# Rescheduling the early second layer norm and the weight quantisation steps across the engines: a separate x2 staging buffer, a slot predicate, and reordered slot bodies and tails

A Trainium2 kernel in raw Bass, reviewed for correctness before it was run.

## The reference

~~~python
import numpy as np
import jax
import jax.numpy as jnp
def _softmax(x, axis=-1):
    return jax.nn.softmax(x, axis=axis)
def _gelu(x):
    return jax.nn.gelu(x, approximate=True)
def _silu(x):
    return jax.nn.silu(x)
def _sigmoid(x):
    return jax.nn.sigmoid(x)
def _layernorm(x, axis=-1, eps=1e-05):
    m = jnp.mean(x, axis=axis, keepdims=True)
    v = jnp.var(x, axis=axis, keepdims=True)
    return (x - m) / jnp.sqrt(v + eps)
def _scatter_add(tgt, idx, src, axis=0):
    return tgt.at[idx].add(src)
def _segment_sum(src, seg, n):
    return jax.ops.segment_sum(src, seg, n)
kernel_name = 'mk_xattn_ffn_d1_seqx_r4_6b01bd'
def setup_inputs(seed: int=0):
    np.random.seed(seed)
    _w = jnp.asarray
    def _rec_inputs():
        import jax
        import jax.numpy as jnp
        _rk = jax.random.key(seed)
        x = -0.0005207 + 1.001 * jax.random.normal(jax.random.fold_in(_rk, 1), (16, 128, 512), jnp.float32)
        _lenS = 128 - jax.random.randint(jax.random.fold_in(_rk, 7), (16,), 0, max(1, 128 // 4) + 1, jnp.int32)
        _lenS2 = 128 - jax.random.randint(jax.random.fold_in(_rk, 8), (16,), 0, max(1, 128 // 4) + 1, jnp.int32)
        _ctx_2048P = jax.random.normal(jax.random.fold_in(_rk, 11), (16, 16, 512), jnp.float32)
        _ctx_2048c = jax.random.dirichlet(jax.random.fold_in(_rk, 511), 0.3 * jnp.ones((16,), jnp.float32), (16, 128))
        _ctx_2048t = jnp.einsum('bsk,bkd->bsd', _ctx_2048c, _ctx_2048P)
        _ctx_2048t = _ctx_2048t * jax.lax.rsqrt(jnp.mean(jnp.square(_ctx_2048t)) + 1e-12) * 0.953939
        ctx_2048 = -0.000514642 + 1.00011 * (_ctx_2048t + 0.3 * jax.random.normal(jax.random.fold_in(_rk, 611), (16, 128, 512), jnp.float32))
        return (x, ctx_2048)
    x, ctx_2048 = _rec_inputs()
    def _L0_xattn_setup():
        import jax, jax.numpy as jnp
        import numpy as np
        from math import sqrt
        key = jax.random.key(seed)
        kq, kk, kv = jax.random.split(key, 3)
        B, D, N = (8, 128, 512)
        Q = jax.random.normal(kq, (B, D, N), dtype=jnp.float32)
        K = jax.random.normal(kk, (B, D, N), dtype=jnp.float32)
        V = jax.random.normal(kv, (B, D, N), dtype=jnp.float32)
        return {'Q': Q, 'K': K, 'V': V}
    _L0_xattn_all = _L0_xattn_setup()
    _L0_xattn_in = {k: v for k, v in _L0_xattn_all.items() if k in ()}
    del _L0_xattn_all
    def _L0_ffn_setup():
        import jax, jax.numpy as jnp
        import numpy as np
        GROUP_SIZE = 64
        def ternary_quant(w_fp32, g=GROUP_SIZE):
            w = w_fp32.astype(jnp.bfloat16)
            w_g = w.reshape(-1, g)
            scale = jnp.clip(jnp.mean(jnp.abs(w_g), axis=-1, keepdims=True), 1e-08, None)
            q = jnp.clip(jnp.round(w_g / scale), -1, 1)
            w_hat = (q * scale).reshape(w.shape)
            return w + jax.lax.stop_gradient(w_hat - w)
        def rms_norm(x):
            eps = jnp.finfo(x.dtype).eps.astype(jnp.float32)
            xf = x.astype(jnp.float32)
            inv = jax.lax.rsqrt(jnp.mean(xf * xf, axis=-1, keepdims=True) + eps)
            return (xf * inv).astype(x.dtype)
        key = jax.random.key(seed)
        k1, k2, k3 = jax.random.split(key, 3)
        B, S, D = (2, 512, 512)
        H = 4 * D
        x = jax.random.normal(k1, (B, S, D), dtype=jnp.float32).astype(jnp.bfloat16)
        w_gate_up = jax.random.normal(k2, (2 * H, D), dtype=jnp.float32) * 0.02
        w_proj = jax.random.normal(k3, (D, H), dtype=jnp.float32) * 0.02
        return {'x': x, 'w_gate_up': w_gate_up, 'w_proj': w_proj}
    _L0_ffn_all = _L0_ffn_setup()
    _L0_ffn_in = {k: v for k, v in _L0_ffn_all.items() if k in ('w_gate_up', 'w_proj')}
    del _L0_ffn_all
    return {'x': x, 'ctx_2048': ctx_2048, 'L0_ffn_w_gate_up': _L0_ffn_in['w_gate_up'], 'L0_ffn_w_proj': _L0_ffn_in['w_proj']}
def reference(x, ctx_2048, L0_ffn_w_gate_up, L0_ffn_w_proj):
    import jax
    import jax.numpy as jnp
    def _L0_xattn_ref(Q, K, V):
        import jax, jax.numpy as jnp
        import numpy as np
        from math import sqrt
        dk = Q.shape[1]
        x = jnp.einsum('bdn,bdm->bnm', Q, K) / sqrt(dk)
        score = jax.nn.sigmoid(x)
        out = jnp.einsum('bvn,bnm->bvm', V, score)
        return out
    def _L0_ffn_ref(x, w_gate_up, w_proj):
        import jax, jax.numpy as jnp
        import numpy as np
        GROUP_SIZE = 64
        def ternary_quant(w_fp32, g=GROUP_SIZE):
            w = w_fp32.astype(jnp.bfloat16)
            w_g = w.reshape(-1, g)
            scale = jnp.clip(jnp.mean(jnp.abs(w_g), axis=-1, keepdims=True), 1e-08, None)
            q = jnp.clip(jnp.round(w_g / scale), -1, 1)
            w_hat = (q * scale).reshape(w.shape)
            return w + jax.lax.stop_gradient(w_hat - w)
        def rms_norm(x):
            eps = jnp.finfo(x.dtype).eps.astype(jnp.float32)
            xf = x.astype(jnp.float32)
            inv = jax.lax.rsqrt(jnp.mean(xf * xf, axis=-1, keepdims=True) + eps)
            return (xf * inv).astype(x.dtype)
        wq_gu = ternary_quant(w_gate_up)
        gu = jnp.einsum('bsd,hd->bsh', x, wq_gu)
        gate, up = jnp.split(gu, 2, axis=-1)
        h = jax.nn.silu(gate) * up
        hn = rms_norm(h)
        wq_p = ternary_quant(w_proj)
        return jnp.einsum('bsh,dh->bsd', hn, wq_p)
    x = x + _L0_xattn_ref(_layernorm(x, axis=-1), ctx_2048, ctx_2048)
    x = x + _L0_ffn_ref(_layernorm(x, axis=-1), L0_ffn_w_gate_up, L0_ffn_w_proj)
    return x
_drawn_inputs = setup_inputs
def setup_inputs(seed=0):
    import zlib
    import numpy as np
    out = dict(_drawn_inputs(seed))
    spreads = {}
    factors = {}
    for name, (base, spread) in spreads.items():
        noise = np.random.default_rng([zlib.crc32(name.encode()), seed]).standard_normal(out[name].shape)
        drawn = base * np.exp(spread * noise) if base else spread * noise
        out[name] = jnp.asarray(drawn.astype(out[name].dtype))
    for name, factor in factors.items():
        out[name] = (out[name] * factor).astype(out[name].dtype)
    return out
~~~

## The kernel before

This version passed the check below.

~~~python
from contextlib import ExitStack
import concourse.bass as bass
from concourse import mybir
F32 = mybir.dt.float32
F32R = mybir.dt.float32r
F16 = mybir.dt.float16
BF16 = mybir.dt.bfloat16
U32 = mybir.dt.uint32
ALU = mybir.AluOpType
ACT = mybir.ActivationFunctionType
AX = mybir.AxisListType
P = 128
GROUP = 64
X_SCALE = 2048.0
BF16_1E8 = 1.0011717677116394e-08
LN_EPS = 1e-5
RMS_EPS = 2.0 ** -23
def wait(engine, semaphore, value):
    if isinstance(value, int) and value <= 0:
        return
    engine.wait_ge(semaphore, value)
def alone(engine, semaphore, value, made, count):
    engine.wait_ge(made, count)
    wait(engine, semaphore, value)
def row(tensor, i):
    if isinstance(i, int):
        return tensor[:, i, :]
    return tensor[:, bass.ds(i, 1), :].rearrange("p a n -> p (a n)")
def xattn_ffn(nc, x, ctx, w_gate_up, w_proj, out):
    B, S, D = x.shape
    H = w_proj.shape[1]
    KD = D // P
    HC = H // P
    TILES = B
    TPB = 4
    BLOCKS = TILES // TPB
    TOK = TPB * P
    W_COLS = 2 * D
    GPS = W_COLS // GROUP
    GU_STEPS = 2 * H // P // 2
    PER_J = 4
    NJ = HC // PER_J
    LAST = B - 1
    LN2_AT = B - TPB
    assert S == P and D == 512 and H == 4 * D and GU_STEPS == B
    with ExitStack() as stack:
        def sb(name, shape, dt, at=stack):
            return at.enter_context(nc.sbuf_tensor(name, shape, dt))
        def psum(name, shape, dt):
            return stack.enter_context(nc.psum_tensor(name, shape, dt))
        def sem(name):
            return stack.enter_context(nc.semaphore(name))
        X1 = sb("X1", [P, TILES, D], F32)
        WT = sb("WT", [P, 2 * H // P, D], BF16)
        x2T = sb("x2T", [P, 2 * TPB, 2 * D], F16)
        normed = [sb(f"normed{i}", [P, D], F32) for i in range(2)]
        x2_parts = sb("x2_parts", [P, 2, D], F16)
        w_in = [sb(f"w_in{i}", [P, W_COLS], BF16) for i in range(2)]
        w_abs = sb("w_abs", [P, W_COLS], BF16)
        w_q = sb("w_q", [P, W_COLS], BF16)
        scale_b = sb("scale_b", [P, W_COLS], BF16)
        half_b = sb("half_b", [P, W_COLS], BF16)
        w_sum = sb("w_sum", [P, GPS], F32)
        w_scale = sb("w_scale", [P, GPS], BF16)
        ident = sb("ident", [P, P], F32)
        ident16 = sb("ident16", [P, P], F16)
        identb = sb("identb", [P, P], BF16)
        ones = sb("ones", [P, 1], F32)
        neg_half = sb("neg_half", [P, TPB], F32)
        stats = sb("stats", [P, 6], F32)
        mean_var = [sb(f"mean_var{i}", [P, 2], F32) for i in range(2)]
        var_eps = [sb(f"var_eps{i}", [P, 1], F32) for i in range(2)]
        rstd = [sb(f"rstd{i}", [P, 1], F32) for i in range(2)]
        stats2 = sb("stats2", [P, 6], F32)
        mean_var2 = sb("mean_var2", [P, 2], F32)
        var_eps2 = sb("var_eps2", [P, 1], F32)
        rstd2 = sb("rstd2", [P, 1], F32)
        mean_sq = sb("mean_sq", [P, TPB], F32)
        inv_rms = sb("inv_rms", [P, TPB], F32)
        with ExitStack() as phase1:
            C = [sb(f"C{i}", [P, D], F32, phase1) for i in range(2)]
            scores = [sb(f"scores{i}", [P, KD, D], F32, phase1) for i in range(2)]
            VT = [sb(f"VT{i}", [P, D], F32, phase1) for i in range(2)]
            q_hi = [sb(f"q_hi{i}", [P, D], F32R, phase1) for i in range(2)]
            q_lo = [sb(f"q_lo{i}", [P, D], F32R, phase1) for i in range(2)]
            k_hi = [sb(f"k_hi{i}", [P, D], F32R, phase1) for i in range(2)]
            k_lo = [sb(f"k_lo{i}", [P, D], F32R, phase1) for i in range(2)]
        with ExitStack() as phase2:
            h_hi = sb("h_hi", [P, HC, TOK], F32R, phase2)
            h_lo = sb("h_lo", [P, HC, TOK], F32R, phase2)
            WpT = sb("WpT", [P, HC, D], F32R, phase2)
            silu = [sb(f"silu{i}", [P, TOK], F32, phase2) for i in range(2)]
            h = [sb(f"h{i}", [P, TOK], F32, phase2) for i in range(2)]
            h_sq = sb("h_sq", [P, TOK], F32, phase2)
            sq_acc = sb("sq_acc", [P, TOK], F32, phase2)
        pair = [psum(f"pair{i}", [P, 2, D], F32) for i in range(2)]
        acc = [psum(f"acc{i}", [P, D], F32) for i in range(2)]
        w_bank = psum("w_bank", [P, 2 * D], BF16)
        x_bank = psum("x_bank", [P, 2 * D], F16)
        attn_out, vt_bank = acc
        ss_bank = w_bank[:, 0:2 * TPB].bitcast(F32)
        x_in = [sem(f"x_in{i}") for i in range(2)]
        ctx_in = [sem(f"ctx_in{i}") for i in range(2)]
        wt_in = [sem(f"wt_in{i}") for i in range(2)]
        out_done = sem("out_done")
        ident_made, consts_made, idents_cast = sem("ident_made"), sem("consts_made"), sem("idents_cast")
        s_stats, var_ready, rstd_ready, q_ready = sem("s_stats"), sem("var_ready"), sem("rstd_ready"), sem("q_ready")
        kh_ready, qh_ready, kl_ready, ql_ready = sem("kh_ready"), sem("qh_ready"), sem("kl_ready"), sem("ql_ready")
        vt_done, vt_ready = sem("vt_done"), sem("vt_ready")
        qk_done, sig_ready, av_done, res_ready = sem("qk_done"), sem("sig_ready"), sem("av_done"), sem("res_ready")
        wsum_ready, wscale_ready, wabs_ready, wb_ready, w_step, w_quant = (
            sem("wsum_ready"), sem("wscale_ready"), sem("wabs_ready"), sem("wb_ready"), sem("w_step"), sem("w_quant"))
        wt_done, wt_ready = sem("wt_done"), sem("wt_ready")
        s_stats2, var2_ready, rstd2_ready, x2_ready = sem("s_stats2"), sem("var2_ready"), sem("rstd2_ready"), sem("x2_ready")
        x2h_ready, x2l_ready, xt_done, xt_ready = sem("x2h_ready"), sem("x2l_ready"), sem("xt_done"), sem("xt_ready")
        gate_done, up_done, silu_ready, h_ready = sem("gate_done"), sem("up_done"), sem("silu_ready"), sem("h_ready")
        hh_ready, hl_ready, sq_ready, acc_ready = sem("hh_ready"), sem("hl_ready"), sem("sq_ready"), sem("acc_ready")
        ss_done, ms_ready, inv_ready = sem("ss_done"), sem("ms_ready"), sem("inv_ready")
        proj_done, out_ready = sem("proj_done"), sem("out_ready")
        FREE = 2
        def batch(dram, b):
            if isinstance(b, int):
                return dram[b]
            return dram[bass.ds(b, 1)].rearrange("a s d -> (a s) d")
        wg_rows = w_gate_up.rearrange("(n t p) d -> n p t d", t=2, p=P)
        wp_rows = w_proj.rearrange("(j p) (f c) -> f j p c", p=P, c=W_COLS)
        WP_STEPS = wp_rows.shape[0] * wp_rows.shape[1]
        STEPS = GU_STEPS + WP_STEPS
        block = stack.enter_context(nc.Block())
        @block.sync
        def _(sp):
            def load(b, p):
                if not isinstance(b, int) or b >= 2:
                    sp.wait_ge(var_ready, b - 1)
                sp.dma_start(row(X1, b), batch(x, b)).then_inc(x_in[p], 16)
                if not isinstance(b, int) or b >= 2:
                    sp.wait_ge(kl_ready, b - 1)
                    sp.wait_ge(vt_done, b - 1)
                sp.dma_start(C[p][:, :], batch(ctx, b)).then_inc(ctx_in[p], 16)
            load(0, 0)
            load(1, 1)
            with sp.Fori(1, B // 2) as i:
                for p in range(2):
                    load(i * 2 + p, p)
            with sp.Fori(0, TILES) as t:
                sp.wait_ge(out_ready, t + 1)
                sp.dma_start(batch(out, t), row(X1, t)).then_inc(out_done, 16)
            sp.wait_ge(out_done, 16 * TILES)
        @block.gpsimd
        def _(pool):
            def load_w(n, p):
                wait(pool, w_quant, n - 1)
                src = wg_rows[n] if isinstance(n, int) else wg_rows[bass.ds(n, 1)].rearrange("a p t d -> (a p) t d")
                pool.dma_start(w_in[p][:, :].rearrange("p (t d) -> p t d", t=2), src).then_inc(wt_in[p], 16)
            def load_wp(j, f):
                wait(pool, w_quant, j * 2 + (GU_STEPS + f - 1))
                src = wp_rows[f, j] if isinstance(j, int) else wp_rows[f, bass.ds(j, 1)].rearrange("a p c -> (a p) c")
                pool.dma_start(w_in[f][:, :], src).then_inc(wt_in[f], 16)
            def rstd_of(b, p):
                pool.wait_ge(var_ready, b + 1)
                nc.gpsimd.tensor_tensor(rstd[p][:, :], var_eps[p][:, :], neg_half[:, 0:1], ALU.pow).then_inc(rstd_ready, 1)
            def low_parts(b, p):
                wait(pool, qk_done, 2 * (b - 1))
                pool.wait_ge(kh_ready, b + 1)
                nc.gpsimd.tensor_tensor(k_lo[p][:, :], C[p][:, :], k_hi[p][:, :].bitcast(F32),
                                        ALU.subtract).then_inc(kl_ready, 1)
                pool.wait_ge(qh_ready, b + 1)
                nc.gpsimd.tensor_tensor(q_lo[p][:, :], normed[p][:, :], q_hi[p][:, :].bitcast(F32),
                                        ALU.subtract).then_inc(ql_ready, 1)
            def rstd2_of(t):
                pool.wait_ge(var2_ready, t + 1)
                nc.gpsimd.tensor_tensor(rstd2[:, :], var_eps2[:, :], neg_half[:, 0:1], ALU.pow).then_inc(rstd2_ready, 1)
            def x2_low(t, p):
                pool.wait_ge(x2h_ready, t + 1)
                nc.gpsimd.tensor_tensor(x2_parts[:, 1, :], normed[p][:, :], x2_parts[:, 0, :],
                                        ALU.subtract).then_inc(x2l_ready, 1)
            load_w(0, 0)
            load_w(1, 1)
            nc.gpsimd.memset(ident[:, :], 0.0).then_inc(ident_made, 1)
            pool.wait_ge(ident_made, 1)
            nc.gpsimd.affine_select(out=ident[:, :], in_=ident[:, :], compare_op=ALU.not_equal, fill=1.0, base=0,
                                    pattern=[[-1, P]], channel_multiplier=1).then_inc(ident_made, 1)
            pool.wait_ge(consts_made, 2)
            rstd_of(0, 0)
            low_parts(0, 0)
            rstd_of(1, 1)
            def slot(b, p):
                if not isinstance(b, int) or b + 1 <= LAST:
                    low_parts(b + 1, 1 - p)
                if not isinstance(b, int) or b + 2 <= LAST:
                    rstd_of(b + 2, p)
                if isinstance(b, int) and b >= LN2_AT:
                    rstd2_of(b - LN2_AT)
                    x2_low(b - LN2_AT, p)
                if not isinstance(b, int) or b + 2 < GU_STEPS:
                    load_w(b + 2, p)
                else:
                    load_wp(0, p)
            slot(0, 0)
            slot(1, 1)
            with pool.Fori(1, LN2_AT // 2) as i:
                slot(i * 2, 0)
                slot(i * 2 + 1, 1)
            for b in range(LN2_AT, B):
                slot(b, b % 2)
            load_wp(1, 0)
            def ffn_block(b):
                first = isinstance(b, int) and b == 0
                last = isinstance(b, int) and b == BLOCKS - 1
                alone(pool, ss_done, b, consts_made, 2)
                nc.gpsimd.memset(sq_acc[:, :], 0.0).then_inc(acc_ready, 1)
                def chunks(j, odd=False, even=False):
                    for cc in range(PER_J):
                        g = b * HC + j * PER_J + cc
                        if first:
                            pool.wait_ge(hh_ready, g + 1)
                            nc.gpsimd.tensor_tensor(row(h_lo, j * PER_J + cc), h[cc % 2][:, :],
                                                    row(h_hi, j * PER_J + cc).bitcast(F32),
                                                    ALU.subtract).then_inc(hl_ready, 1)
                        pool.wait_ge(sq_ready, g + 1)
                        pool.wait_ge(acc_ready, g + b + 1)
                        nc.gpsimd.tensor_tensor(sq_acc[:, :], sq_acc[:, :], h_sq[:, :], ALU.add).then_inc(acc_ready, 1)
                        if cc == 0 and not last:
                            rstd2_of((b + 1) * TPB + j)
                        if cc == 1 and not last:
                            x2_low((b + 1) * TPB + j, 0)
                        if cc == 2 and odd:
                            load_wp(j + 1, 1)
                        if cc == 3 and even:
                            load_wp(j + 2, 0)
                if first:
                    with pool.Fori(0, NJ - 2) as j:
                        chunks(j, True, True)
                    chunks(NJ - 2, True)
                    chunks(NJ - 1)
                else:
                    with pool.Fori(0, NJ) as j:
                        chunks(j)
                pool.wait_ge(ms_ready, b + 1)
                nc.gpsimd.tensor_tensor(inv_rms[:, :], mean_sq[:, :], neg_half[:, :], ALU.pow).then_inc(inv_ready, 1)
            ffn_block(0)
            with pool.Fori(1, BLOCKS - 1) as b:
                ffn_block(b)
            ffn_block(BLOCKS - 1)
        @block.scalar
        def _(act):
            def kq_high(b, p, landed):
                wait(act, qk_done, 2 * (b - 1))
                act.wait_ge(ctx_in[p], landed)
                nc.scalar.activation(k_hi[p][:, :], C[p][:, :], ACT.Copy).then_inc(kh_ready, 1)
                act.wait_ge(q_ready, b + 1)
                nc.scalar.activation(q_hi[p][:, :], normed[p][:, :], ACT.Copy).then_inc(qh_ready, 1)
            def spread_scales(n):
                act.wait_ge(wscale_ready, n + 1)
                wait(act, w_step, n * 4 - 2)
                s = w_scale[:, :].unsqueeze(2).broadcast_to([P, GPS, GROUP])
                nc.scalar.activation(half_b[:, :].rearrange("p (g e) -> p g e", e=GROUP), s, ACT.Copy,
                                     scale=0.5).then_inc(wb_ready, 1)
                nc.scalar.activation(scale_b[:, :].rearrange("p (g e) -> p g e", e=GROUP), s,
                                     ACT.Copy).then_inc(wb_ready, 1)
            def wt_out(n):
                act.wait_ge(wt_done, n + 1)
                dst = WT[:, bass.ds(n * 2, 2), :] if not isinstance(n, int) else WT[:, 2 * n:2 * n + 2, :]
                nc.scalar.activation(dst.rearrange("p a n -> p (a n)"), w_bank[:, :], ACT.Copy).then_inc(wt_ready, 1)
            def x2_high(t, p):
                act.wait_ge(x2_ready, t + 1)
                wait(act, xt_done, t)
                nc.scalar.activation(x2_parts[:, 0, :], normed[p][:, :], ACT.Copy).then_inc(x2h_ready, 1)
            def xt_out(t, at):
                act.wait_ge(xt_done, t + 1)
                nc.scalar.activation(row(x2T, at), x_bank[:, :], ACT.Copy).then_inc(xt_ready, 1)
            kq_high(0, 0, 16)
            spread_scales(0)
            def slot(b, p, half):
                if not isinstance(b, int) or b + 1 <= LAST:
                    kq_high(b + 1, 1 - p, 16 * (half + 1 + p))
                act.wait_ge(vt_done, b + 1)
                wait(act, av_done, b - 1)
                nc.scalar.activation(VT[p][:, :], vt_bank[:, :], ACT.Copy).then_inc(vt_ready, 1)
                for i in range(2):
                    act.wait_ge(qk_done, b * 2 + i + 1)
                    nc.scalar.activation(scores[p][:, 2 * i:2 * i + 2, :], pair[i][:, :, :], ACT.Sigmoid,
                                         scale=float(S) ** -0.5).then_inc(sig_ready, 1)
                spread_scales(b + 1)
                if not isinstance(b, int) or b >= 1:
                    wt_out(b - 1)
                if isinstance(b, int) and b > LN2_AT:
                    xt_out(b - LN2_AT - 1, b - LN2_AT - 1)
                if isinstance(b, int) and b >= LN2_AT:
                    x2_high(b - LN2_AT, p)
            slot(0, 0, 0)
            slot(1, 1, 0)
            with act.Fori(1, LN2_AT // 2) as i:
                slot(i * 2, 0, i)
                slot(i * 2 + 1, 1, i)
            for b in range(LN2_AT, B):
                slot(b, b % 2, b // 2)
            spread_scales(GU_STEPS + 1)
            wt_out(LAST)
            xt_out(TPB - 1, TPB - 1)
            def ffn_block(b, at_next):
                first = isinstance(b, int) and b == 0
                last = isinstance(b, int) and b == BLOCKS - 1
                def chunks(j, more=False):
                    for cc in range(PER_J):
                        g = b * HC + j * PER_J + cc
                        p = cc % 2
                        act.wait_ge(gate_done, g + 1)
                        nc.scalar.activation(silu[p][:, :], pair[p][:, 0, :], ACT.Silu,
                                             scale=1.0 / X_SCALE).then_inc(silu_ready, 1)
                        if first and cc in (1, 3):
                            wp_out(j, cc // 2)
                        act.wait_ge(h_ready, g + 1 + FREE)
                        act.wait_ge(acc_ready, g + b + 1)
                        nc.scalar.activation(h_sq[:, :], h[p][:, :], ACT.Square).then_inc(sq_ready, 1)
                        if more and cc in (1, 3):
                            spread_scales(j * 2 + (GU_STEPS + 2 + cc // 2))
                        if cc == 1 and not last:
                            x2_high((b + 1) * TPB + j, 0)
                        if cc == 3 and not last:
                            xt_out((b + 1) * TPB + j, at_next * TPB + j)
                if first:
                    with act.Fori(0, NJ - 1) as j:
                        chunks(j, True)
                    chunks(NJ - 1)
                else:
                    with act.Fori(0, NJ) as j:
                        chunks(j)
            def wp_out(j, f):
                act.wait_ge(wt_done, j * 2 + (GU_STEPS + f + 1))
                dst = WpT[:, 8 * f:8 * f + 8, bass.ds(j * P, P)]
                nc.scalar.activation(dst, w_bank[:, :].rearrange("p (c d) -> p c d", d=P), ACT.Copy).then_inc(wt_ready, 1)
            ffn_block(0, 1)
            with act.Fori(1, BLOCKS - 1) as b:
                ffn_block(b, b - 1)
            ffn_block(BLOCKS - 1, 0)
        @block.vector
        def _(dve):
            def ln1_stats(b, p, landed):
                dve.wait_ge(x_in[p], landed)
                nc.vector.bn_stats(stats[:, :], row(X1, b)).then_inc(s_stats, 1)
                dve.wait_ge(s_stats, b * 2 + 1)
            def ln1_variance(b, p):
                nc.vector.bn_aggr(mean_var[p][:, :], stats[:, :]).then_inc(s_stats, 1)
                dve.wait_ge(s_stats, b * 2 + 2)
                nc.vector.tensor_scalar(var_eps[p][:, :], mean_var[p][:, 1:2], LN_EPS, None,
                                        ALU.add).then_inc(var_ready, 1)
            def ln1_apply(b, p):
                dve.wait_ge(rstd_ready, b + 1)
                wait(dve, ql_ready, b - 1)
                nc.vector.tensor_scalar(normed[p][:, :], row(X1, b), mean_var[p][:, 0:1], rstd[p][:, :],
                                        ALU.subtract, ALU.mult).then_inc(q_ready, 1)
            def residual(b):
                dve.wait_ge(av_done, b + 1)
                nc.vector.tensor_tensor(row(X1, b), row(X1, b), attn_out[:, :], ALU.add).then_inc(res_ready, 1)
            def group_scales(n, p, landed):
                dve.wait_ge(wt_in[p], landed)
                nc.vector.tensor_reduce(w_sum[:, :], w_in[p][:, :].rearrange("p (g e) -> p g e", e=GROUP), AX.X, ALU.add,
                                        apply_absolute_value=True).then_inc(wsum_ready, 1)
            def round_scales(n):
                dve.wait_ge(wsum_ready, n + 1)
                wait(dve, wb_ready, n * 2)
                nc.vector.tensor_scalar(w_scale[:, :], w_sum[:, :], 1.0 / GROUP, BF16_1E8, ALU.mult,
                                        ALU.max).then_inc(wscale_ready, 1)
            def magnitudes(n, p):
                wait(dve, w_quant, n)
                nc.vector.tensor_scalar(w_abs[:, :].bitcast(U32), w_in[p][:, :].bitcast(U32), 0x7FFF7FFF, None,
                                        ALU.bitwise_and).then_inc(wabs_ready, 1)
            def q_mask(n):
                wait(dve, wt_done, n)
                dve.wait_ge(wb_ready, n * 2 + 1)
                dve.wait_ge(wabs_ready, n + 1)
                nc.vector.tensor_tensor(w_q[:, :], w_abs[:, :], half_b[:, :], ALU.is_gt).then_inc(w_step, 1)
            def q_hat(n):
                dve.wait_ge(wb_ready, n * 2 + 2)
                dve.wait_ge(w_step, n * 4 + 1)
                nc.vector.tensor_tensor(w_q[:, :], w_q[:, :], scale_b[:, :], ALU.mult).then_inc(w_step, 1)
            def q_minus(n):
                dve.wait_ge(w_step, n * 4 + 2)
                nc.vector.tensor_tensor(w_q[:, :], w_q[:, :], w_abs[:, :], ALU.subtract).then_inc(w_step, 1)
            def q_plus(n):
                dve.wait_ge(w_step, n * 4 + 3)
                nc.vector.tensor_tensor(w_q[:, :], w_q[:, :], w_abs[:, :], ALU.add).then_inc(w_step, 1)
            def q_sign(n, p):
                dve.wait_ge(w_step, n * 4 + 4)
                nc.vector.scalar_tensor_tensor(w_q[:, :].bitcast(U32), w_in[p][:, :].bitcast(U32), 0x80008000,
                                               w_q[:, :].bitcast(U32), ALU.bitwise_and,
                                               ALU.bitwise_or).then_inc(w_quant, 1)
            def ln2_stats(t):
                wait(dve, rstd2_ready, t)
                nc.vector.bn_stats(stats2[:, :], row(X1, t)).then_inc(s_stats2, 1)
                dve.wait_ge(s_stats2, t * 2 + 1)
            def ln2_variance(t):
                nc.vector.bn_aggr(mean_var2[:, :], stats2[:, :]).then_inc(s_stats2, 1)
                dve.wait_ge(s_stats2, t * 2 + 2)
                nc.vector.tensor_scalar(var_eps2[:, :], mean_var2[:, 1:2], X_SCALE ** -2, LN_EPS * X_SCALE ** -2,
                                        ALU.mult, ALU.add).then_inc(var2_ready, 1)
            def ln2_apply(t, p):
                dve.wait_ge(rstd2_ready, t + 1)
                wait(dve, x2l_ready, t)
                nc.vector.tensor_scalar(normed[p][:, :], row(X1, t), mean_var2[:, 0:1], rstd2[:, :],
                                        ALU.subtract, ALU.mult).then_inc(x2_ready, 1)
            nc.vector.memset(ones[:, :], 1.0).then_inc(consts_made, 1)
            nc.vector.memset(neg_half[:, :], -0.5).then_inc(consts_made, 1)
            ln1_stats(0, 0, 16)
            ln1_variance(0, 0)
            dve.wait_ge(ident_made, 2)
            nc.vector.tensor_copy(ident16[:, :], ident[:, :]).then_inc(idents_cast, 1)
            nc.vector.tensor_copy(identb[:, :], ident[:, :]).then_inc(idents_cast, 1)
            ln1_apply(0, 0)
            ln1_stats(1, 1, 16)
            ln1_variance(1, 1)
            group_scales(0, 0, 16)
            round_scales(0)
            magnitudes(0, 0)
            def slot(b, p, half):
                if isinstance(b, int) and b > LN2_AT:
                    dve.wait_ge(x2l_ready, b - LN2_AT)
                if not isinstance(b, int) or b + 1 <= LAST:
                    ln1_apply(b + 1, 1 - p)
                if not isinstance(b, int) or b >= 2:
                    residual(b - 2)
                q_mask(b)
                group_scales(b + 1, 1 - p, 16 * (half + 1 + p))
                q_hat(b)
                round_scales(b + 1)
                ahead = not isinstance(b, int) or b + 2 <= LAST
                if ahead:
                    ln1_stats(b + 2, p, 16 * (half + 2))
                q_minus(b)
                if ahead:
                    ln1_variance(b + 2, p)
                if isinstance(b, int) and b >= LN2_AT:
                    ln2_stats(b - LN2_AT)
                q_plus(b)
                if isinstance(b, int) and b >= LN2_AT:
                    ln2_variance(b - LN2_AT)
                q_sign(b, p)
                magnitudes(b + 1, 1 - p)
                if isinstance(b, int) and b >= LN2_AT:
                    dve.wait_ge(ql_ready, b + 1)
                    ln2_apply(b - LN2_AT, p)
            slot(0, 0, 0)
            slot(1, 1, 0)
            with dve.Fori(1, LN2_AT // 2) as i:
                slot(i * 2, 0, i)
                slot(i * 2 + 1, 1, i)
            for b in range(LN2_AT, B):
                slot(b, b % 2, b // 2)
            residual(LAST - 1)
            n = GU_STEPS
            q_mask(n)
            group_scales(n + 1, 1, 16 * ((n + 1) // 2 + 1))
            q_hat(n)
            round_scales(n + 1)
            q_minus(n)
            q_plus(n)
            q_sign(n, 0)
            magnitudes(n + 1, 1)
            residual(LAST)
            dve.wait_ge(sig_ready, 2 * B)
            dve.sem_inc(h_ready, FREE)
            dve.sem_inc(hl_ready, FREE)
            def ffn_block(b):
                first = isinstance(b, int) and b == 0
                last = isinstance(b, int) and b == BLOCKS - 1
                def chunks(j, odd=False, even=False):
                    for cc in range(PER_J):
                        c = j * PER_J + cc
                        g = b * HC + j * PER_J + cc
                        p = cc % 2
                        n = j * 2 + (GU_STEPS + 1 + cc // 2)
                        step = (odd, odd, even, even)[cc]
                        more = step and (cc < 2 and even or cc >= 2)
                        f = 1 - cc // 2
                        if cc == 0 and not last:
                            ln2_stats((b + 1) * TPB + j)
                        dve.wait_ge(silu_ready, g + 1)
                        dve.wait_ge(up_done, g + 1)
                        dve.wait_ge(hl_ready, g + 1)
                        nc.vector.tensor_tensor(h[p][:, :], silu[p][:, :], pair[p][:, 1, :], ALU.mult).then_inc(h_ready, 1)
                        if step and p == 0:
                            q_mask(n)
                        if step and p == 1:
                            q_minus(n)
                        if cc == 0 and not last:
                            ln2_variance((b + 1) * TPB + j)
                        dve.wait_ge(h_ready, g + 1 + FREE)
                        nc.vector.tensor_copy(row(h_hi, c), h[p][:, :]).then_inc(hh_ready, 1)
                        if cc == 1 and not last:
                            ln2_apply((b + 1) * TPB + j, 0)
                        if not first:
                            dve.wait_ge(hh_ready, g + 1)
                            nc.vector.tensor_tensor(row(h_lo, c), h[p][:, :], row(h_hi, c).bitcast(F32),
                                                    ALU.subtract).then_inc(hl_ready, 1)
                        if step and p == 0:
                            q_hat(n)
                            if more:
                                group_scales(n + 1, 1 - f, j * 16 + 16 * ((GU_STEPS + 2 + cc // 2) // 2 + 1))
                                round_scales(n + 1)
                        if step and p == 1:
                            q_plus(n)
                            q_sign(n, f)
                            if more:
                                magnitudes(n + 1, 1 - f)
                if first:
                    with dve.Fori(0, NJ - 1) as j:
                        chunks(j, True, True)
                    chunks(NJ - 1, True)
                else:
                    with dve.Fori(0, NJ) as j:
                        chunks(j)
                dve.wait_ge(ss_done, b + 1)
                nc.vector.tensor_scalar(mean_sq[:, :], ss_bank, 1.0 / H, RMS_EPS * X_SCALE ** 2,
                                        ALU.mult, ALU.add).then_inc(ms_ready, 1)
                dve.wait_ge(inv_ready, b + 1)
                for u in range(TPB):
                    t = b * TPB + u
                    dve.wait_ge(proj_done, t + 1)
                    nc.vector.scalar_tensor_tensor(row(X1, t), acc[u % 2][:, :], inv_rms[:, u:u + 1], row(X1, t),
                                                   ALU.mult, ALU.add).then_inc(out_ready, 1)
            ffn_block(0)
            with dve.Fori(1, BLOCKS - 1) as b:
                ffn_block(b)
            ffn_block(BLOCKS - 1)
        @block.tensor
        def _(pe):
            def transpose_ctx(b, p, landed):
                pe.wait_ge(ctx_in[p], landed)
                wait(pe, vt_ready, b)
                for n in range(KD):
                    last = nc.tensor.transpose(vt_bank[:, n * P:(n + 1) * P], C[p][:, n * P:(n + 1) * P], ident[:, :])
                last.then_inc(vt_done, 1)
            def qk(b, p):
                pe.wait_ge(kl_ready, b + 1)
                pe.wait_ge(ql_ready, b + 1)
                for i in range(2):
                    wait(pe, sig_ready, b * 2 + i - 1)
                    for r in range(2):
                        n = slice((2 * i + r) * P, (2 * i + r + 1) * P)
                        for a, (left, right) in enumerate(((q_hi, k_hi), (q_hi, k_lo), (q_lo, k_hi))):
                            last = nc.tensor.matmul(pair[i][:, r, :], left[p][:, n], right[p][:, :],
                                                    start=(a == 0), stop=(a == 2))
                    last.then_inc(qk_done, 1)
            def transpose_w(n):
                pe.wait_ge(w_quant, n + 1)
                wait(pe, wt_ready, n)
                for k in range(W_COLS // P):
                    last = nc.tensor.transpose(w_bank[:, k * P:(k + 1) * P], w_q[:, k * P:(k + 1) * P], identb[:, :])
                last.then_inc(wt_done, 1)
            def attend(b, p):
                pe.wait_ge(sig_ready, b * 2 + 2)
                pe.wait_ge(vt_ready, b + 1)
                wait(pe, res_ready, b)
                for n in range(KD):
                    last = nc.tensor.matmul(attn_out[:, :], VT[p][:, n * P:(n + 1) * P], scores[p][:, n, :],
                                            start=(n == 0), stop=(n == KD - 1))
                last.then_inc(av_done, 1)
            def transpose_x2(t):
                pe.wait_ge(x2l_ready, t + 1)
                wait(pe, xt_ready, t)
                for part in range(2):
                    for k in range(KD):
                        at = (part * KD + k) * P
                        last = nc.tensor.transpose(x_bank[:, at:at + P], x2_parts[:, part, k * P:(k + 1) * P],
                                                   ident16[:, :])
                last.then_inc(xt_done, 1)
            def slot(b, p, half):
                transpose_ctx(b, p, 16 * (half + 1))
                qk(b, p)
                if not isinstance(b, int) or b >= 1:
                    transpose_w(b - 1)
                    if isinstance(b, int) and b > LN2_AT:
                        transpose_x2(b - LN2_AT - 1)
                    attend(b - 1, 1 - p)
            pe.wait_ge(ident_made, 2)
            pe.wait_ge(idents_cast, 2)
            slot(0, 0, 0)
            slot(1, 1, 0)
            with pe.Fori(1, LN2_AT // 2) as i:
                slot(i * 2, 0, i)
                slot(i * 2 + 1, 1, i)
            for b in range(LN2_AT, B):
                slot(b, b % 2, b // 2)
            transpose_w(LAST)
            transpose_x2(TPB - 1)
            attend(LAST, 1)
            def ffn_block(b, at):
                first = isinstance(b, int) and b == 0
                last_block = isinstance(b, int) and b == BLOCKS - 1
                with pe.Fori(0, NJ) as j:
                    pe.wait_ge(xt_ready, b * TPB + TPB)
                    for cc in range(PER_J):
                        g = b * HC + j * PER_J + cc
                        p = cc % 2
                        pe.wait_ge(h_ready, g + (FREE - 1))
                        for side, done in ((0, gate_done), (1, up_done)):
                            w = row(WT, j * PER_J + (side * HC + cc))
                            for k in range(KD):
                                for part in range(2):
                                    n = (part * KD + k) * P
                                    rows = (x2T[:, at * TPB:(at + 1) * TPB, n:n + P] if isinstance(at, int)
                                            else x2T[:, bass.ds(at * TPB, TPB), n:n + P])
                                    last = nc.tensor.matmul(pair[p][:, side, :], w[:, k * P:(k + 1) * P], rows,
                                                            start=(k == 0 and part == 0),
                                                            stop=(k == KD - 1 and part == 1))
                            last.then_inc(done, 1)
                        if first and cc in (0, 2):
                            transpose_w(j * 2 + (GU_STEPS + cc // 2))
                        if cc == 2 and not last_block:
                            transpose_x2((b + 1) * TPB + j)
                if first:
                    pe.wait_ge(wt_ready, STEPS)
                for u in range(TPB):
                    wait(pe, out_ready, b * TPB + (u - 1))
                    for c in range(HC):
                        if u == 0:
                            pe.wait_ge(hl_ready, b * HC + (c + 1 + FREE))
                        for part, rows in enumerate((h_hi, h_lo)):
                            last = nc.tensor.matmul(acc[u % 2][:, :], rows[:, c, u * P:(u + 1) * P], WpT[:, c, :],
                                                    start=(c == 0 and part == 0), stop=(c == HC - 1 and part == 1))
                    last.then_inc(proj_done, 1)
                    if u == 0:
                        pe.wait_ge(acc_ready, b * (HC + 1) + (HC + 1))
                        wait(pe, ms_ready, b)
                        for v in range(TPB):
                            ss = nc.tensor.matmul(ss_bank[:, v:v + 1], sq_acc[:, v * P:(v + 1) * P], ones[:, :],
                                                  start=True, stop=True)
                        ss.then_inc(ss_done, 1)
            pe.wait_ge(wt_ready, GU_STEPS)
            ffn_block(0, 0)
            with pe.Fori(1, BLOCKS - 1) as b:
                ffn_block(b, b * -1 + 2)
            ffn_block(BLOCKS - 1, 1)
def kernel(x, ctx_2048, L0_ffn_w_gate_up, L0_ffn_w_proj):
    import numpy as np
    import concourse.bacc as bacc
    from concourse.bass_utils import run_bass_kernel_spmd
    nc = bacc.Bacc("TRN2", target_bir_lowering=False, num_devices=1)
    arrays, args = {}, []
    for name, a in (("x", x), ("ctx", ctx_2048), ("w_gate_up", L0_ffn_w_gate_up), ("w_proj", L0_ffn_w_proj)):
        arrays[name] = np.ascontiguousarray(a)
        args.append(nc.dram_tensor(name, arrays[name].shape, mybir.dt.from_np(arrays[name].dtype),
                                   kind="ExternalInput").ap())
    args.append(nc.dram_tensor("out", arrays["x"].shape, F32, kind="ExternalOutput").ap())
    xattn_ffn(nc, *args)
    return run_bass_kernel_spmd(nc, [arrays], core_ids=[0]).results[0]["out"]
~~~

## The change

The change loosens the coupling between the attention phase and the preparation of the first FFN block. The early layer-norm rows go to a new buffer, `x2_early`, so they no longer share `normed` with the attention queries, and a predicate `ln2_slot(b)` selects the slots that carry this work. PE transposes each x2 tile in the same slot in which it is made, after `attend`, and ACT evacuates it one slot later. The vector steps of the weight quantiser are reordered so that independent instructions sit between dependent ones, and the weight loads are issued earlier on the Pool queue.

~~~diff
--- before.py
+++ after.py
@@ -84,8 +84,9 @@
             q_hi = [sb(f"q_hi{i}", [P, D], F32R, phase1) for i in range(2)]
             q_lo = [sb(f"q_lo{i}", [P, D], F32R, phase1) for i in range(2)]
             k_hi = [sb(f"k_hi{i}", [P, D], F32R, phase1) for i in range(2)]
             k_lo = [sb(f"k_lo{i}", [P, D], F32R, phase1) for i in range(2)]
+            x2_early = sb("x2_early", [P, D], F32, phase1)
         with ExitStack() as phase2:
             h_hi = sb("h_hi", [P, HC, TOK], F32R, phase2)
             h_lo = sb("h_lo", [P, HC, TOK], F32R, phase2)
             WpT = sb("WpT", [P, HC, D], F32R, phase2)
@@ -117,8 +118,10 @@
         hh_ready, hl_ready, sq_ready, acc_ready = sem("hh_ready"), sem("hl_ready"), sem("sq_ready"), sem("acc_ready")
         ss_done, ms_ready, inv_ready = sem("ss_done"), sem("ms_ready"), sem("inv_ready")
         proj_done, out_ready = sem("proj_done"), sem("out_ready")
         FREE = 2
+        def ln2_slot(b):
+            return isinstance(b, int) and LN2_AT <= b < LN2_AT + TPB
         def batch(dram, b):
             if isinstance(b, int):
                 return dram[b]
             return dram[bass.ds(b, 1)].rearrange("a s d -> (a s) d")
@@ -169,11 +172,11 @@
                                         ALU.subtract).then_inc(ql_ready, 1)
             def rstd2_of(t):
                 pool.wait_ge(var2_ready, t + 1)
                 nc.gpsimd.tensor_tensor(rstd2[:, :], var_eps2[:, :], neg_half[:, 0:1], ALU.pow).then_inc(rstd2_ready, 1)
-            def x2_low(t, p):
+            def x2_low(t, rows):
                 pool.wait_ge(x2h_ready, t + 1)
-                nc.gpsimd.tensor_tensor(x2_parts[:, 1, :], normed[p][:, :], x2_parts[:, 0, :],
+                nc.gpsimd.tensor_tensor(x2_parts[:, 1, :], rows[:, :], x2_parts[:, 0, :],
                                         ALU.subtract).then_inc(x2l_ready, 1)
             load_w(0, 0)
             load_w(1, 1)
             nc.gpsimd.memset(ident[:, :], 0.0).then_inc(ident_made, 1)
@@ -188,15 +191,16 @@
                 if not isinstance(b, int) or b + 1 <= LAST:
                     low_parts(b + 1, 1 - p)
                 if not isinstance(b, int) or b + 2 <= LAST:
                     rstd_of(b + 2, p)
-                if isinstance(b, int) and b >= LN2_AT:
+                if ln2_slot(b):
                     rstd2_of(b - LN2_AT)
-                    x2_low(b - LN2_AT, p)
                 if not isinstance(b, int) or b + 2 < GU_STEPS:
                     load_w(b + 2, p)
                 else:
                     load_wp(0, p)
+                if ln2_slot(b):
+                    x2_low(b - LN2_AT, x2_early)
             slot(0, 0)
             slot(1, 1)
             with pool.Fori(1, LN2_AT // 2) as i:
                 slot(i * 2, 0)
@@ -221,12 +225,12 @@
                         pool.wait_ge(acc_ready, g + b + 1)
                         nc.gpsimd.tensor_tensor(sq_acc[:, :], sq_acc[:, :], h_sq[:, :], ALU.add).then_inc(acc_ready, 1)
                         if cc == 0 and not last:
                             rstd2_of((b + 1) * TPB + j)
+                        if cc == 1 and odd:
+                            load_wp(j + 1, 1)
                         if cc == 1 and not last:
-                            x2_low((b + 1) * TPB + j, 0)
-                        if cc == 2 and odd:
-                            load_wp(j + 1, 1)
+                            x2_low((b + 1) * TPB + j, normed[0])
                         if cc == 3 and even:
                             load_wp(j + 2, 0)
                 if first:
                     with pool.Fori(0, NJ - 2) as j:
@@ -261,12 +265,12 @@
             def wt_out(n):
                 act.wait_ge(wt_done, n + 1)
                 dst = WT[:, bass.ds(n * 2, 2), :] if not isinstance(n, int) else WT[:, 2 * n:2 * n + 2, :]
                 nc.scalar.activation(dst.rearrange("p a n -> p (a n)"), w_bank[:, :], ACT.Copy).then_inc(wt_ready, 1)
-            def x2_high(t, p):
+            def x2_high(t, rows):
                 act.wait_ge(x2_ready, t + 1)
                 wait(act, xt_done, t)
-                nc.scalar.activation(x2_parts[:, 0, :], normed[p][:, :], ACT.Copy).then_inc(x2h_ready, 1)
+                nc.scalar.activation(x2_parts[:, 0, :], rows[:, :], ACT.Copy).then_inc(x2h_ready, 1)
             def xt_out(t, at):
                 act.wait_ge(xt_done, t + 1)
                 nc.scalar.activation(row(x2T, at), x_bank[:, :], ACT.Copy).then_inc(xt_ready, 1)
             kq_high(0, 0, 16)
@@ -283,22 +287,21 @@
                                          scale=float(S) ** -0.5).then_inc(sig_ready, 1)
                 spread_scales(b + 1)
                 if not isinstance(b, int) or b >= 1:
                     wt_out(b - 1)
-                if isinstance(b, int) and b > LN2_AT:
-                    xt_out(b - LN2_AT - 1, b - LN2_AT - 1)
-                if isinstance(b, int) and b >= LN2_AT:
-                    x2_high(b - LN2_AT, p)
+                if isinstance(b, int) and ln2_slot(b - 1):
+                    xt_out(b - 1 - LN2_AT, b - 1 - LN2_AT)
+                if ln2_slot(b):
+                    x2_high(b - LN2_AT, x2_early)
             slot(0, 0, 0)
             slot(1, 1, 0)
             with act.Fori(1, LN2_AT // 2) as i:
                 slot(i * 2, 0, i)
                 slot(i * 2 + 1, 1, i)
             for b in range(LN2_AT, B):
                 slot(b, b % 2, b // 2)
+            wt_out(LAST)
             spread_scales(GU_STEPS + 1)
-            wt_out(LAST)
-            xt_out(TPB - 1, TPB - 1)
             def ffn_block(b, at_next):
                 first = isinstance(b, int) and b == 0
                 last = isinstance(b, int) and b == BLOCKS - 1
                 def chunks(j, more=False):
@@ -315,9 +318,9 @@
                         nc.scalar.activation(h_sq[:, :], h[p][:, :], ACT.Square).then_inc(sq_ready, 1)
                         if more and cc in (1, 3):
                             spread_scales(j * 2 + (GU_STEPS + 2 + cc // 2))
                         if cc == 1 and not last:
-                            x2_high((b + 1) * TPB + j, 0)
+                            x2_high((b + 1) * TPB + j, normed[0])
                         if cc == 3 and not last:
                             xt_out((b + 1) * TPB + j, at_next * TPB + j)
                 if first:
                     with act.Fori(0, NJ - 1) as j:
@@ -394,12 +397,12 @@
                 nc.vector.bn_aggr(mean_var2[:, :], stats2[:, :]).then_inc(s_stats2, 1)
                 dve.wait_ge(s_stats2, t * 2 + 2)
                 nc.vector.tensor_scalar(var_eps2[:, :], mean_var2[:, 1:2], X_SCALE ** -2, LN_EPS * X_SCALE ** -2,
                                         ALU.mult, ALU.add).then_inc(var2_ready, 1)
-            def ln2_apply(t, p):
+            def ln2_apply(t, rows):
                 dve.wait_ge(rstd2_ready, t + 1)
                 wait(dve, x2l_ready, t)
-                nc.vector.tensor_scalar(normed[p][:, :], row(X1, t), mean_var2[:, 0:1], rstd2[:, :],
+                nc.vector.tensor_scalar(rows[:, :], row(X1, t), mean_var2[:, 0:1], rstd2[:, :],
                                         ALU.subtract, ALU.mult).then_inc(x2_ready, 1)
             nc.vector.memset(ones[:, :], 1.0).then_inc(consts_made, 1)
             nc.vector.memset(neg_half[:, :], -0.5).then_inc(consts_made, 1)
             ln1_stats(0, 0, 16)
@@ -413,34 +416,31 @@
             group_scales(0, 0, 16)
             round_scales(0)
             magnitudes(0, 0)
             def slot(b, p, half):
-                if isinstance(b, int) and b > LN2_AT:
-                    dve.wait_ge(x2l_ready, b - LN2_AT)
                 if not isinstance(b, int) or b + 1 <= LAST:
                     ln1_apply(b + 1, 1 - p)
                 if not isinstance(b, int) or b >= 2:
                     residual(b - 2)
                 q_mask(b)
-                group_scales(b + 1, 1 - p, 16 * (half + 1 + p))
-                q_hat(b)
-                round_scales(b + 1)
                 ahead = not isinstance(b, int) or b + 2 <= LAST
                 if ahead:
                     ln1_stats(b + 2, p, 16 * (half + 2))
-                q_minus(b)
+                q_hat(b)
                 if ahead:
                     ln1_variance(b + 2, p)
-                if isinstance(b, int) and b >= LN2_AT:
+                if ln2_slot(b):
                     ln2_stats(b - LN2_AT)
+                q_minus(b)
+                if ln2_slot(b):
+                    ln2_variance(b - LN2_AT)
                 q_plus(b)
-                if isinstance(b, int) and b >= LN2_AT:
-                    ln2_variance(b - LN2_AT)
+                group_scales(b + 1, 1 - p, 16 * (half + 1 + p))
                 q_sign(b, p)
+                round_scales(b + 1)
                 magnitudes(b + 1, 1 - p)
-                if isinstance(b, int) and b >= LN2_AT:
-                    dve.wait_ge(ql_ready, b + 1)
-                    ln2_apply(b - LN2_AT, p)
+                if ln2_slot(b):
+                    ln2_apply(b - LN2_AT, x2_early)
             slot(0, 0, 0)
             slot(1, 1, 0)
             with dve.Fori(1, LN2_AT // 2) as i:
                 slot(i * 2, 0, i)
@@ -449,14 +449,14 @@
                 slot(b, b % 2, b // 2)
             residual(LAST - 1)
             n = GU_STEPS
             q_mask(n)
-            group_scales(n + 1, 1, 16 * ((n + 1) // 2 + 1))
             q_hat(n)
-            round_scales(n + 1)
             q_minus(n)
             q_plus(n)
+            group_scales(n + 1, 1, 16 * ((n + 1) // 2 + 1))
             q_sign(n, 0)
+            round_scales(n + 1)
             magnitudes(n + 1, 1)
             residual(LAST)
             dve.wait_ge(sig_ready, 2 * B)
             dve.sem_inc(h_ready, FREE)
@@ -481,29 +481,27 @@
                         nc.vector.tensor_tensor(h[p][:, :], silu[p][:, :], pair[p][:, 1, :], ALU.mult).then_inc(h_ready, 1)
                         if step and p == 0:
                             q_mask(n)
                         if step and p == 1:
-                            q_minus(n)
+                            q_sign(n, f)
                         if cc == 0 and not last:
                             ln2_variance((b + 1) * TPB + j)
                         dve.wait_ge(h_ready, g + 1 + FREE)
                         nc.vector.tensor_copy(row(h_hi, c), h[p][:, :]).then_inc(hh_ready, 1)
                         if cc == 1 and not last:
-                            ln2_apply((b + 1) * TPB + j, 0)
+                            ln2_apply((b + 1) * TPB + j, normed[0])
                         if not first:
                             dve.wait_ge(hh_ready, g + 1)
                             nc.vector.tensor_tensor(row(h_lo, c), h[p][:, :], row(h_hi, c).bitcast(F32),
                                                     ALU.subtract).then_inc(hl_ready, 1)
                         if step and p == 0:
                             q_hat(n)
-                            if more:
-                                group_scales(n + 1, 1 - f, j * 16 + 16 * ((GU_STEPS + 2 + cc // 2) // 2 + 1))
-                                round_scales(n + 1)
-                        if step and p == 1:
+                            q_minus(n)
                             q_plus(n)
-                            q_sign(n, f)
-                            if more:
-                                magnitudes(n + 1, 1 - f)
+                        if step and p == 1 and more:
+                            group_scales(n + 1, 1 - f, j * 16 + 16 * ((GU_STEPS + 2 + cc // 2) // 2 + 1))
+                            magnitudes(n + 1, 1 - f)
+                            round_scales(n + 1)
                 if first:
                     with dve.Fori(0, NJ - 1) as j:
                         chunks(j, True, True)
                     chunks(NJ - 1, True)
@@ -569,11 +567,11 @@
                 transpose_ctx(b, p, 16 * (half + 1))
                 qk(b, p)
                 if not isinstance(b, int) or b >= 1:
                     transpose_w(b - 1)
-                    if isinstance(b, int) and b > LN2_AT:
-                        transpose_x2(b - LN2_AT - 1)
                     attend(b - 1, 1 - p)
+                    if ln2_slot(b):
+                        transpose_x2(b - LN2_AT)
             pe.wait_ge(ident_made, 2)
             pe.wait_ge(idents_cast, 2)
             slot(0, 0, 0)
             slot(1, 1, 0)
@@ -582,9 +580,8 @@
                 slot(i * 2 + 1, 1, i)
             for b in range(LN2_AT, B):
                 slot(b, b % 2, b // 2)
             transpose_w(LAST)
-            transpose_x2(TPB - 1)
             attend(LAST, 1)
             def ffn_block(b, at):
                 first = isinstance(b, int) and b == 0
                 last_block = isinstance(b, int) and b == BLOCKS - 1
~~~

## The check

The check is the build for the chip, then a run in the instruction-level simulator with its race detector on. The run must end, and the outputs must be finite and agree with the reference within bounds. The ways it can end:

A. it passes
B. a data race: two accesses to the same memory (SBUF, PSUM or DRAM) that nothing orders, a PSUM bank conflict among them
C. a semaphore race: a wait that different increments can meet, or an increment or clear that is not ordered with a wait and can change what the wait sees
D. deadlock or hang: instructions wait on each other for ever, whether the build finds the cycle, the simulator stops, or the run times out
E. NaN or inf turns up in an output or on the way
F. wrong values: finite, but they differ from the reference by more than the check allows
G. a read of memory that was never written or still holds another tile's data, or an access out of bounds
H. the build refuses the kernel: no space, an operand or instruction that the hardware rules do not allow, or a check of the builder such as low-precision accumulation
I. the chip stops the program with an error

## The review, before the run

Constants: B = 16, TPB = 4, HC = 16, GU_STEPS = 16, and `LN2_AT = B - TPB` = 12, which the diff leaves alone. Slots run 0, 1, a loop over 2..11, then 12..15.

**SBUF and `x2_early`.** Phase 1 grows from 40 to 42 KiB per partition and phase 2 is 108 KiB, so the peak is unchanged. `x2_early` sits at 40–42 KiB, under `h_lo` chunk 4. Pool makes the last read (`x2_low(3)`) and also writes that `h_lo` chunk; PE waits `x2l_ready >= 4` before the gate matmuls, and Pool's `hh_ready` wait before that write follows those matmuls through ACT and DVE, while ACT's read is covered through `x2h_ready`. Between tiles, DVE's rewrite waits `x2l_ready >= t`. Safe.

**`mean_var2`, `rstd2`, `x2_parts`, `x_bank`.** DVE loses its slot-opening wait on `x2l_ready`. `q_mask(b)` still waits `wt_done >= b`. That transpose follows PE's `transpose_x2(b-13)`, which waits `x2l_ready`, so `mean_var2` is not rewritten early. `x2_high` waits `xt_done >= t`, and `transpose_x2` waits `xt_ready >= t`. Safe.

**Quantiser order.** `group_scales(b+1)` comes after `q_mask(b)`, whose `wb_ready >= 2b+1` covers the old reader of `w_sum`. `round_scales` keeps its `wsum_ready` and `wb_ready` waits, and `magnitudes` keeps `w_quant`. In slot 15, `wt_in[0] >= 144` is nine loads: eight gate/up plus `load_wp(0, 0)`. In the FFN, `load_wp(j+1, 1)` at cc 1 needs `w_quant >= 2j+18`, which `q_sign(2j+17)` now supplies at cc 1. Safe.

**Cycles within slots 12..15.** PE's `transpose_x2(t)` at the end of slot b needs DVE's `ln2_apply(t)`. DVE needs only `transpose_w(b-1)` and earlier from PE's slot b. No cycle.

**Count of `xt_ready`: least trust.** PE now calls `transpose_x2(0..3)` in slots 12, 13, 14 and 15, so `xt_done` reaches 4. ACT drains under `if isinstance(b, int) and ln2_slot(b - 1): xt_out(b - 1 - LN2_AT, ...)`. The predicate holds for b-1 = 12..15, that is b = 13..16. The loop is `for b in range(LN2_AT, B)`, so b stops at 15.

- Slot 13 runs `xt_out(0)`.
- Slot 14 runs `xt_out(1)`.
- Slot 15 runs `xt_out(2)`.
- Slot 16 does not exist, and the tail call `xt_out(TPB - 1, TPB - 1)` was deleted.

So `xt_ready` is 3 when the slots end, and tile 3 stays in `x_bank`. The deletion would suit an `LN2_AT` at least one slot earlier, but it is still 12.

Following each engine to its next stop:

- **PE** finishes `transpose_w(LAST)` and `attend(LAST, 1)`, and passes `wt_ready >= 16` because `wt_out(LAST)` survives. It enters `ffn_block(0, 0)` and stops at `pe.wait_ge(xt_ready, b * TPB + TPB)`, which asks for 4.
- **ACT** finishes `wt_out(LAST)` and `spread_scales(17)`, then stops in chunk 0 at `act.wait_ge(gate_done, g + 1)`. The next increment of `xt_ready` is `xt_out(4)` at cc 3, behind this wait.
- **DVE** stops at `silu_ready >= 1`, which ACT owes.
- **Pool** clears `sq_acc` and stops at `hh_ready >= 1`, which DVE owes.
- **SP** stops at `out_ready >= 1`.

PE waits for ACT's fourth `xt_out`, and ACT waits for PE's first gate matmul. No other code increments `xt_ready`, so timing cannot break the cycle. No output tile is ever stored.

If PE did get past the wait, `x2T` row 3 would never have been written, but the wait prevents that read.

**Numerics and shapes.** `x2_early` is [P, D] F32 like `normed`, and the arithmetic is unchanged. No new operand form appears, so a build refusal is unlikely. No unordered access was found before the stall.

Restoring the tail drain of tile 3 after the slots, before the FFN, closes the cycle. Moving `LN2_AT` to 10 would also bring the fourth drain inside the slots.

Chances: A 2%, B 2%, C 1%, D 92%, E 0.5%, F 0.5%, G 1%, H 1%, I 0%.

Forecast: D.

## The result

The version deadlocked.

~~~text
DeadlockException: Deadlock detected!
simulate(): machine quiescent with 6 timeline(s) still parked — deadlock:
  core 0 I-1447: parked on SemWait { wait: SyncWait { sync_type: semaphore, id: 142, ant_name: Some("silu_ready"), wait_mode: sem_ge_reg, wait_value: None, wait_reg: Some("DVE_tmp_1443") }, receive_overhead_ns: 11 }
  core 0 I-3849: parked on SemWait { wait: SyncWait { sync_type: semaphore, id: 152, ant_name: Some("out_ready"), wait_mode: sem_ge_reg, wait_value: None, wait_reg: Some("SP_tmp_104") }, receive_overhead_ns: 0 }
  core 0 I-3854: parked on SemWait { wait: SyncWait { sync_type: semaphore, id: 144, ant_name: Some("hh_ready"), wait_mode: sem_ge_reg, wait_value: None, wait_reg: Some("Pool_tmp_257") }, receive_overhead_ns: 8 }
  core 0 I-3939: parked on SemWait { wait: SyncWait { sync_type: semaphore, id: 139, ant_name: Some("xt_ready"), wait_mode: sem_ge_imm, wait_value: Some(4), wait_reg: None }, receive_overhead_ns: 12 }
  core 0 I-753: parked on SemWait { wait: SyncWait { sync_type: semaphore, id: 140, ant_name: Some("gate_done"), wait_mode: sem_ge_reg, wait_value: None, wait_reg: Some("Activation_tmp_750") }, receive_overhead_ns: 8 }
  core 0 I-755: parked on DeviceAcquire { device: Engine { engine: Activation, component: WAIT_STAGE }, role: OTHER, parts: DeviceParts { mask: 65535, mode: 0 } }
  Core 0: PE waits for ACT, ACT waits for PE.
  The program has branches, so an instruction said to be still to come may never run.
  Core 0: PE is stuck at I-3939 (FusedRegOps, just before kernel.py:601): xt_ready (Sem139) is 3 and must be >= 4. ACT I-838 (Activation, kernel.py:275) would add 1, but comes 34 instructions after I-753, where ACT is stuck; 2 more instructions would add to it.
  Core 0: ACT is stuck at I-753 (Activation, kernel.py:312): gate_done (Sem140) is 0 and must be >= 1. PE I-2366 (Matmult, kernel.py:601) would add 1, but comes 12 instructions after I-3939, where PE is stuck; 11 more instructions would add to it.
  Core 0: DVE is stuck at I-1447 (EventSemaphore, just before kernel.py:481): silu_ready (Sem142) is 0 and must be >= 1. ACT I-753 (Activation, kernel.py:312) would add 1, but ACT is stuck at it; 15 more instructions would add to it.
  Core 0: PL is stuck at I-3854 (FusedRegOps, just before kernel.py:221): hh_ready (Sem144) is 0 and must be >= 1. DVE I-1471 (TensorCopy, kernel.py:489) would add 1, but comes 11 instructions after I-1447, where DVE is stuck; 15 more instructions would add to it.
[cut]
~~~

## The repair

A later version passed the same check. Against the failing version:

~~~diff
--- before.py
+++ after.py
@@ -41,7 +41,7 @@
     PER_J = 4
     NJ = HC // PER_J
     LAST = B - 1
-    LN2_AT = B - TPB
+    LN2_AT = B - TPB - 2
     assert S == P and D == 512 and H == 4 * D and GU_STEPS == B
     with ExitStack() as stack:
         def sb(name, shape, dt, at=stack):
~~~

## Why

**The fault.** The change takes one drain out of the scalar engine's program and puts nothing in its place. Two lines do it together:

- the tail call `xt_out(TPB - 1, TPB - 1)` after the slots is deleted;
- the slots run `xt_out` only under `if isinstance(b, int) and ln2_slot(b - 1):`, one slot after the tile is made.

`LN2_AT` is still `B - TPB`, which is 16 - 4 = 12. `ln2_slot(b - 1)` holds for b = 13, 14, 15 and 16, but `for b in range(LN2_AT, B)` ends at 15. So `xt_out(0)`, `xt_out(1)` and `xt_out(2)` run in slots 13, 14 and 15. The fourth call belongs to a slot that does not exist. `xt_ready` stops at 3, the value in the tool's message.

**The order of events.** PE no longer has its own tail call, but it needs none. It calls `transpose_x2(b - LN2_AT)` in slots 12 to 15, which makes all four tiles. It then finishes `transpose_w(LAST)` and `attend(LAST, 1)`, passes `pe.wait_ge(wt_ready, GU_STEPS)`, and enters `ffn_block(0, 0)`.

There the first wait is `pe.wait_ge(xt_ready, b * TPB + TPB)`, with the value 4. On PE this wait comes before the matmuls that increment `gate_done`.

On ACT, `act.wait_ge(gate_done, g + 1)` at cc 0 comes before the next `xt_out` in code order, which is the one under `if cc == 3 and not last:`. The tool places that increment 34 instructions after ACT's stop. PE therefore waits for ACT's fourth `xt_ready`, and ACT waits for PE's first `gate_done`.

That cc 3 call is also behind PE a second time. It waits for `xt_done` to reach 5, and PE's fifth `transpose_x2` follows the gate matmuls.

The other stops are consequences. DVE waits for `silu_ready`, which ACT owes. Pool waits for `hh_ready`, which DVE owes. SP waits for `out_ready`, whose increments on DVE come after the FFN chunks. The parked I-755 is on the ACT engine's `WAIT_STAGE`; no further dependence needs to be assumed for it.

**The repair.** Its only line sets `LN2_AT = B - TPB - 2`, which is 10.

- `ln2_slot` now holds for slots 10 to 13.
- The drains fall in slots 11 to 14, all inside `range(LN2_AT, B)`.
- `xt_ready` reaches 4 before ACT enters the FFN, so PE's wait is met.

The loops `Fori(1, LN2_AT // 2)` now cover slots 2 to 9, so each slot still runs once. The rows are ready in time, because `residual(3)` runs in slot 5 and `ln2_stats(3)` in slot 13.

This is a cure and not a silencing. The missing copy of tile 3 into `x2T` is now made, and the wait keeps its value of 4. Lowering the wait to 3 would not have been a repair: row 3 of `x2T` would be read unwritten, and PE's fifth `transpose_x2` also waits for `xt_ready` to reach 4.

Restoring `xt_out(TPB - 1, TPB - 1)` before the FFN, with `LN2_AT` at 12, should also close the gap (not run).

**Not settled.** The failing run stops before the first FFN matmul, so it says nothing about later code with `LN2_AT` at 12. The passing run covers that code only with the value 10. The evidence gives no timing for either placement.

## On a chip

A chip should hang as well, because the cycle rests on semaphore counts in each engine's program order and not on timing or on a rule of the checker. The Trainium skill, page "Debugging Trainium Hangs", lists an unsatisfiable set of semaphore waits as a cause of kernel hangs; the run would be expected to end in an execution timeout. It was not run on a chip.

## The review in hindsight

The review was right in letter and cause. The deciding step was to set the predicate's range against the loop's range: "The predicate holds for b-1 = 12..15, that is b = 13..16", while the loop ends at 15 and the tail call is gone.

It then put both sides in program order: PE's wait for 4 before its first gate matmul, and ACT's next `xt_out` behind `gate_done`. The tool reports the same cycle, the same value of 3, and the stops the review named for DVE, Pool and SP.

It also noted that the deletion fits an earlier `LN2_AT`, and named 10, the value the repair uses. The checks it listed as safe are not contradicted by the run of the repaired version. One phrase is loose: "at least one slot earlier" would admit 11, where `Fori(1, LN2_AT // 2)` ends at slot 9 and `range(LN2_AT, B)` begins at 11, so slot 10 would be skipped. The value the review named, 10, is even and has no such gap.

## What to carry to other kernels

When a pipelined step runs one slot after its producer, the last item needs either a slot after its producer's last one that the loop still reaches, as in the repair, or a call after the loop. If a change deletes such a tail call, count the consumer's calls with the actual loop bounds, and do so for each engine separately, since PE here needed no tail call while ACT did. Then compare the total of increments with the largest value waited for before the next increment can come. A predicate that is true for four values gives four calls only if the loop reaches all four.
